# A change to a kernel

A Trainium2 kernel in raw Bass. Each change is traced through the code before it is run; then its result is given, and at the end why.

## The inputs

From the reference program:

~~~python
kernel_name = 'mk_flamingo_gated_d2_seqx_r8_74b1d4'
~~~

The reference program's inputs, by name, type and shape:

~~~text
x: float32 [4, 256, 256]
itok_BxS_13_99985: int32 [4, 256]
ctx_2048: float32 [4, 256, 256]
g_xattn: float32 [2]
g_ffn: float32 [2]
L0_ffn_w_gate: float32 [1024, 256]
L0_ffn_w_up: float32 [1024, 256]
L0_ffn_w_down: float32 [256, 1024]
L1_xattn_Wq: float32 [256, 2048]
L1_xattn_Wk: float32 [256, 2048]
L1_xattn_Wv: float32 [256, 2048]
L1_xattn_Wo: float32 [2048, 256]
L1_ffn_gate_w: float32 [32, 256]
L1_ffn_gate_bias: float32 [32]
L1_ffn_fc1_w: float32 [128, 256]
L1_ffn_fc2_w: float32 [256, 128]
L1_ffn_w1: float32 [32, 128, 128]
L1_ffn_w2: float32 [32, 128, 128]
L1_ffn_shared_up_w: float32 [512, 256]
L1_ffn_shared_down_w: float32 [256, 512]
~~~

## The kernel

This version passes the check below. Parts that the changes do not touch are left out, as marked.

~~~python
import concourse.bass as bass
from concourse import mybir
from contextlib import ExitStack
def flamingo_two_layer_kernel(nc, x, ids, ctx_t, g_xattn, g_ffn, w_gate_t, w_up_t, w_down_t,
                              w_blocks, w_tail, gate_w_t, gate_bias, fc1_t, fc2_t, ident_in, had_in, cw_scratch, k_scratch, v_scratch, out, batches):
    F32, F32R, BF16, I32 = mybir.dt.float32, mybir.dt.float32r, mybir.dt.bfloat16, mybir.dt.int32
    ALU, ACT, AX = mybir.AluOpType, mybir.ActivationFunctionType, mybir.AxisListType
    P = 128
    T, D = x.shape
    NB = batches
    S = T // NB
    NT = T // P
    DC = D // P
    NG = 2
    GN = NT // NG
    GT = T // NG
    GB = NB // NG
    INTER = w_gate_t.shape[1]
    IC = INTER // P
    NH = 4 * w_blocks.shape[1]
    NU = NG * NH
    E = gate_w_t.shape[1]
    NGRP, TOPG = 4, 2
    EG = E // NGRP
    SI = 4 * P
    SC = SI // P
    NI = NG * E
    LN_EPS, Q_EPS = 1e-5, 1e-5
    ROUTED_SCALE = 2.5
    TOK_PER_EXPERT = 12500 // NB
    ROUND = 12582912.0
    RSQRT_GUESS = float(0x5F3759DF - 2**31)
    QK_SCALE = float(P) ** -0.5
    W_COUNT = float(INTER * D)
    CW_LEAST = 1e-30
    ctx = ExitStack()
    with ctx:
        def sb(name, shape, dt=F32, where=None):
            return (where or ctx).enter_context(nc.sbuf_tensor(name, shape, dt))
        def sem(name):
            return ctx.enter_context(nc.semaphore(name))
# ... lines 42 to 54 left out
        ln_t = sb("ln_t", [P, NT])
        ln_i = sb("ln_i", [P, NT], I32)
        nmax = sb("nmax", [P, GB, 2])
        esum = sb("esum", [P, GB, 2])
        rsum = sb("rsum", [P, GB, 2])
        fc1_raw = sb("fc1_raw", [P, DC, P])
        fc1_hi = sb("fc1_hi", [P, DC, P], F32R)
        fc1_lo = sb("fc1_lo", [P, DC, P], F32R)
        fc2 = sb("fc2", [P, D])
        gw_raw = sb("gw_raw", [P, DC, E])
        gw_hi = sb("gw_hi", [P, DC, E], F32R)
        gw_lo = sb("gw_lo", [P, DC, E], F32R)
        gbias = sb("gbias", [P, E])
        before = sb("before", [P, NGRP, NGRP])
        cwT = [sb(f"cwT{g}", [P, P]) for g in range(NG)]
        early = ExitStack()
        cT_hi = sb("cT_hi", [P, DC, NB * S], F32R, early)
        cT_lo = sb("cT_lo", [P, DC, NB * S], F32R, early)
        kv_w_hi = [sb(f"kv_w_hi{i}", [P, 4 * D], F32R, early) for i in range(2)]
# ... lines 74 to 77 left out
        def head_weights(q, where):
            wq_hi[q] = sb(f"wq_hi{q}", [P, 4 * D], F32R, where)
            wq_lo[q] = sb(f"wq_lo{q}", [P, 4 * D], F32R, where)
            wo_hi[q] = sb(f"wo_hi{q}", [P, 4 * D], F32R, where)
            wo_lo[q] = sb(f"wo_lo{q}", [P, 4 * D], F32R, where)
        head_weights(1, early)
        region = ExitStack()
# ... lines 85 to 121 left out
        region = ExitStack()
# ... lines 123 to 137 left out
        region = ExitStack()
        def keep(*tensors):
            for t in tensors:
                n = 1
                for d in t.shape[1:]:
                    n *= d
                sb("under_" + t.name, [P, n], F32, region)
# ... lines 145 to 171 left out
        cwv = sb("cwv", [P, GN * E], F32, router)
        cwy = sb("cwy", [P, GN * E], F32, router)
        cwt = sb("cwt", [P, GN * E], F32, router)
        router.close()
        keep(wo_hi[0], wo_lo[0])
        e_r = [sb(f"e_r{i}", [P, GT], F32, region) for i in range(2)]
        e_hi = [sb(f"e_hi{i}", [P, GT], F32R, region) for i in range(3)]
        e_lo = [sb(f"e_lo{i}", [P, GT], F32R, region) for i in range(3)]
        e_sq = [sb(f"e_sq{i}", [P, GT], F32, region) for i in range(2)]
        yl = [sb(f"yl{g}", [P, GT], F32, region) for g in range(NG)]
        ex_hi, ex_lo = [None] * 2, [None] * 2
        ex_hi[0] = sb("ex_hi0", [P, 4 * D], F32R, region)
        ex_lo[0] = sb("ex_lo0", [P, 4 * D], F32R, region)
        for q in (2, 3):
            keep(wq_hi[q], wq_lo[q], wo_hi[q], wo_lo[q])
        xl_hi[1] = sb("xl_hi1", [P, GT], F32R, region)
        xl_lo[1] = sb("xl_lo1", [P, GT], F32R, region)
        ex_hi[1] = sb("ex_hi1", [P, 4 * D], F32R, region)
        ex_lo[1] = sb("ex_lo1", [P, 4 * D], F32R, region)
        e_hi.append(sb("e_hi3", [P, GT], F32R, region))
        e_lo.append(sb("e_lo3", [P, GT], F32R, region))
        region.close()
        ps = ctx.enter_context(nc.psum_tensor("ps", [P, 8, 512], F32))
        ld_const, ld_had, ld_ids, ld_gates = sem("ld_const"), sem("ld_had"), sem("ld_ids"), sem("ld_gates")
        ld_ctx = [sem(f"ld_ctx{g}") for g in range(NG)]
        ld_x = [sem(f"ld_x{g}") for g in range(NG)]
        ld_w = [sem(f"ld_w{i}") for i in range(3)]
        ld_small = sem("ld_small")
        ld_blk = [sem(f"ld_blk{i}") for i in range(2)]
        ld_k = [sem(f"ld_k{i}") for i in range(2)]
        ld_v = [sem(f"ld_v{i}") for i in range(2)]
# ... lines 203 to 238 left out
            sem("su_filled"), sem("su_relu"), sem("su_hi_done"), sem("su_taken"), sem("s_done"))
        sd_added = sem("sd_added")
        ln_counted, ln_ready = sem("ln_counted"), sem("ln_ready")
        sc_done, sbias_done, gtop_done, masked_done, left_done, wsel_done, wden_done = (
            sem("sc_done"), sem("sbias_done"), sem("gtop_done"), sem("masked_done"), sem("left_done"), sem("wsel_done"), sem("wden_done"))
        cw_ready, cwT_filled, cwT_done = sem("cw_ready"), sem("cwT_filled"), sem("cwT_done")
        up_filled, root_done, e_hi_done, e_sq_done, down_done = (
            sem("up_filled"), sem("root_done"), sem("e_hi_done"), sem("e_sq_done"), sem("down_done"))
        low_by_pool, low_by_dve = sem("low_by_pool"), sem("low_by_dve")
        yl_done, y4_filled, y4_taken = sem("yl_done"), sem("y4_filled"), sem("y4_taken")
        block = ctx.enter_context(nc.Block())
        Q_BANK, S_BANK, P_BANK, O_BANK, Y_BANK = [0, 1], [2, 3], [4, 5], 1, [6, 7]
        Y0_PAIR = [6, 0, 2, 6, 0, 2, 6, 0]
        UP_BANK = [2, 3, 4, 5]
        BLOCKS = [("K", 0), ("V", 0), ("K", 1), ("V", 1), ("K", 2), ("Q", 0), ("K", 3), ("O", 0), ("V", 2), ("Q", 1), ("V", 3),
                  ("O", 1), ("V", 0), ("Q", 2), ("K", 1), ("O", 2), ("V", 1), ("Q", 3), ("K", 2), ("V", 2), ("O", 3),
                  ("K", 3), ("V", 3), ("S", 0), ("D", 0)] + [("E", q) for q in range(E // 4)]
        STEP_OF_BLOCK = {0: 10, 1: 11, 2: 12, 3: 13, 4: 14, 5: 15, 7: 16, 8: 17, 9: 18, 11: 19, 12: 20, 13: 21, 15: 22,
                         22: 23, 24: 24, 27: 25, 30: 26, 31: 27}
        UNIT_OF_BLOCK = {0: 28, 4: 29, 6: 30, 9: 31, 10: 32}
        LOW_UNIT_OF_BLOCK = {1: 28, 4: 29, 6: 30, 9: 31, 10: 32}
        TASK_IN_STEP = {"m11": ("M", 0), "e11": ("M", 1), "e22": ("N", 0), "m23": ("N", 1), "e23": ("L", 0), "m24": ("X", 0),
                        "e24": ("U", 0), "m25": ("U", 1), "e25": ("U", 2), "m26": ("U", 3), "e30": ("C", 0)}
        TASK_IN_UNIT = {6: ("N", 0), 8: ("N", 1), 10: ("L", 0), 11: ("X", 0), 13: ("U", 0), 15: ("U", 1), 17: ("U", 2), 19: ("U", 3),
                        23: ("C", 0)}
        SHARED_DOWN = {3: (0, 0), 4: (0, 1), 5: (0, 2), 9: (0, 3), 61: (1, 0), 62: (1, 1), 63: (1, 2)}
        def result_at(n):
            return (0, slice(0, D)) if n == NT - 1 else (Y_BANK[n % GN // 2], slice(n % 2 * D, (n % 2 + 1) * D))
        def low_on_pool(i):
            return i in (1, 3, 6, 8, 10, 12, 27, 29, 31) if i < E else i % 3 == 1
        def lows(i, on_pool):
            return sum(low_on_pool(k) == on_pool for k in range(i + 1))
        UNITS, SLOT, SLOT_ENDS = [], {}, {}
# ... lines 272 to 278 left out
        NF = len(UNITS)
        FILLS = {"s0": 3, "s1": 1, "a11": 1, "y2": 1, "y6": 4, "u0": 2, "g1": 1, "u1": 3, "f0": 3, "g2": 1, "f1": 2, "d4": 0, "d5": 1, "c6": 1, "d6": 2}
        FRONT_UNITS = sum(FILLS.values())
# ... lines 282 to 284 left out
        FILL_AT = {}
        for key, n in FILLS.items():
            FILL_AT[key] = range(sum(map(len, FILL_AT.values())), sum(map(len, FILL_AT.values())) + n)
        def fills(key):
            return FILL_AT.get(key, ())
        def fill_bank(k):
            if k in FILL_AT["y2"] or k in FILL_AT["y6"]:
                return 4 + k % 2
            if k < FRONT_UNITS:
                return k % 2
            key = slots[k - FRONT_UNITS]
            return 5 if key == "e0" else 1 if key[0] == "m" else 0
        def units_of(u, what):
            g, quad = u // NH, u % NH // 4
            return [k for k, (kind, q, n, half, j) in enumerate(UNITS)
                    if kind == what and q == quad and half == g and (kind == "V" or n == u % 4)]
        def is_raw(u, what):
            return units_of(u, what)[0] < FRONT_UNITS
        def raws(u, what):
            return sum(is_raw(v, what) for v in range(u + 1))
        def stores_into(b, k):
            return sum(1 if i < FRONT_UNITS else 2 for i in range(b, k + 1, 4))
        STAGES = [("G", 0), ("U", 0), ("H", 2), ("C", 3), ("F", 1), ("D", 3)]
        FFN = [("Q", 0)]
# ... lines 309 to 346 left out
        def _(sp):
            def load_context(g):
                s = slice(g * GT, (g + 1) * GT)
                sp.dma_start(cT_raw[:, :, s], ctx_t[:, s].rearrange("(c p) n -> p c n", p=P)).then_inc(ld_ctx[g], 16)
            def load_block(j):
                kind, quad = BLOCKS[j]
                if j >= 2:
                    sp.wait_ge(blk_done, j - 1)
                src = w_blocks["KVQO".index(kind), quad] if kind in "KVQO" else w_tail["SDE".index(kind) + quad]
                sp.dma_start(blk_raw[j % 2][:, :], src).then_inc(ld_blk[j % 2], 16)
# ... lines 357 to 363 left out
            sp.dma_start(ids_col[:, :], ids.rearrange("(n p) -> p n", p=P),
                         allow_slow_non_contiguous=True).then_inc(ld_ids, 16)
            sp.dma_start(gl[:, 0:2], g_xattn.rearrange("(a t) -> a t", a=1).broadcast_to([P, 2])).then_inc(ld_gates, 16)
            sp.dma_start(gl[:, 2:4], g_ffn.rearrange("(a t) -> a t", a=1).broadcast_to([P, 2])).then_inc(ld_gates, 16)
# ... lines 368 to 373 left out
            sp.dma_start(gw_raw[:, :, :], gate_w_t.rearrange("(c p) n -> p c n", p=P)).then_inc(ld_small, 16)
            sp.dma_start(fc2[:, :], fc2_t).then_inc(ld_small, 16)
            sp.dma_start(gbias[:, :], gate_bias.rearrange("(a t) -> a t", a=1).broadcast_to([P, E])).then_inc(ld_small, 16)
            def store(key):
# ... lines 378 to 430 left out
            def store_weights(g):
                sp.wait_ge(cwT_done, g + 1)
                for j in range(GN):
                    sp.dma_start(scratch[:, g, j, :], cwT[g][j * E:(j + 1) * E, :]).then_inc(cw_stored, 16)
                sp.wait_ge(cw_stored, 16 * GN * (g + 1))
            def load_row(i):
                g, e = i // E, i % E
                if i >= 4:
                    sp.wait_ge(root_done, i - 3)
                sp.dma_start(cw_row[i % 4][:, :], cw_scratch[e:e + 1, g * GT:(g + 1) * GT].broadcast_to([P, GT])).then_inc(ld_cw[i % 4], 16)
# ... lines 441 to 452 left out
                        load_row(i)
            def store_out(g, n0, n1):
                t0, t1 = g * GN + n0, g * GN + n1
                sp.wait_ge(y4_taken, t1)
                sp.dma_start(out[t0 * P:t1 * P, :].rearrange("(n p) d -> p n d", p=P), xr[:, t0:t1, :]).then_inc(out_stored, 16)
            for i in range(4, NI):
                if i == E:
                    store_weights(1)
                load_row(i)
                if i - 4 in UNIT_OF_BLOCK and UNIT_OF_BLOCK[i - 4] + 1 < len(BLOCKS):
                    load_block(UNIT_OF_BLOCK[i - 4] + 1)
                if i == E + 14:
                    store_out(0, 0, GN)
            store_out(1, 0, 2)
            store_out(1, 2, 3)
            store_out(1, 3, GN)
            sp.wait_ge(out_stored, 16 * 4)
        @block.gpsimd
        def _(pool):
            steps = [0]
            def own(ins):
                steps[0] += 1
                ins.then_inc(pool_step, 1)
                pool.wait_ge(pool_step, steps[0])
            nc.gpsimd.memset(ones[:, :], 1.0).then_inc(set_up, 1)
            def block_low(j):
                pool.wait_ge(blk_hi_done, j + 1)
                hi, lo = block_parts(j)
                nc.gpsimd.tensor_tensor(lo[:, :], blk_raw[j % 2][:, :], hi[:, :].bitcast(F32), ALU.subtract).then_inc(blk_done, 1)
            def key_low(u):
                if u < NU and is_raw(u, "K"):
                    pool.wait_ge(k_hi_done, raws(u, "K"))
                    k = k_hl[u % 2]
                    nc.gpsimd.tensor_tensor(k[:, 1, :], k[:, 1, :].bitcast(F32), k[:, 0, :].bitcast(F32), ALU.subtract).then_inc(k_done, 1)
            def value_low(u):
                if u < NU and is_raw(u, "V"):
                    pool.wait_ge(v_hi_done, raws(u, "V"))
                    v = v_hl[u % 2]
                    nc.gpsimd.tensor_tensor(v[:, 1, :], v[:, 1, :].bitcast(F32), v[:, 0, :].bitcast(F32), ALU.subtract).then_inc(v_done, 1)
            pool.wait_ge(blk_hi_done, 1)
            for n in range(4):
# ... lines 494 to 500 left out
            for i in range(3):
# ... lines 502 to 505 left out
                own(nc.gpsimd.tensor_scalar(wraw[i][:, :], wraw[i][:, :], ROUND + 1.0, ROUND - 1.0, ALU.min, ALU.max))
                nc.gpsimd.tensor_scalar(wq8[i][:, :], wraw[i][:, :], -ROUND, 1.0, ALU.add, ALU.mult).then_inc(w_ternary, 1)
            nc.gpsimd.memset(before[:, :, :], 0.0).then_inc(set_up, 1)
            pool.wait_ge(set_up, 2)
            for a in range(1, NGRP):
                last = nc.gpsimd.memset(before[:, a, 0:a], 1.0)
            last.then_inc(set_up, 1)
            pool.wait_ge(ld_small, 64)
            nc.gpsimd.tensor_copy(gw_hi[:, :, :], gw_raw[:, :, :])
            own(nc.gpsimd.tensor_copy(fc1_hi[:, :, :], fc1_raw[:, :, :]))
            nc.gpsimd.tensor_tensor(gw_lo[:, :, :], gw_raw[:, :, :], gw_hi[:, :, :].bitcast(F32), ALU.subtract)
            nc.gpsimd.tensor_tensor(fc1_lo[:, :, :], fc1_raw[:, :, :], fc1_hi[:, :, :].bitcast(F32), ALU.subtract).then_inc(small_split, 1)
            pool.wait_ge(scales_ready, 1)
            block_low(2)
            block_low(3)
            for n in range(NT):
                pool.wait_ge(inner_done, n + 1)
                if n:
                    pool.wait_ge(fly_done, n)
                half = INTER // 2
                src = inner[:, n % 2, :]
                nc.gpsimd.tensor_tensor(fly[:, 0:half], src[:, 0:half], src[:, half:INTER], ALU.add)
                nc.gpsimd.tensor_tensor(fly[:, half:INTER], src[:, 0:half], src[:, half:INTER], ALU.subtract).then_inc(fly_step, 1)
                pool.wait_ge(fly_step, n + 1)
                f = fly[:, :].rearrange("p (a two c) -> p a two c", a=2, two=2)
                d = src.rearrange("p (a two c) -> p a two c", a=2, two=2)
                nc.gpsimd.tensor_tensor(d[:, :, 0], f[:, :, 0], f[:, :, 1], ALU.add)
                nc.gpsimd.tensor_tensor(d[:, :, 1], f[:, :, 0], f[:, :, 1], ALU.subtract).then_inc(fly_done, 1)
                if n == 0:
                    block_low(4)
# ... lines 536 to 547 left out
            def normalise(u, b):
                pool.wait_ge(rsum_done, GB * u + b + 1)
                nc.gpsimd.tensor_tensor(probs[:, b, :, :], probs[:, b, :, :],
                                        rsum[:, b, :].unsqueeze(2).to_broadcast([P, 2, S]), ALU.mult).then_inc(probs_done, 1)
            def shared_low(n):
                pool.wait_ge(su_taken, n + 1)
                nc.gpsimd.tensor_tensor(s_lo[:, n % SC, :], s_sq[:, n % 2, :], s_hi[:, n % SC, :].bitcast(F32), ALU.subtract)\
                    .then_inc(s_done, 1)
            G = nc.gpsimd
            def newton(v, y, t):
                own(G.tensor_tensor(t, y, y, ALU.mult))
                own(G.tensor_tensor(t, t, v, ALU.mult))
                own(G.tensor_scalar(t, t, 0.5, -1.5, ALU.mult, ALU.add))
                return G.tensor_tensor(y, t, y, ALU.mult)
            def norm_factors(g, n):
                c = slice(g * GN, (g + 1) * GN)
                v, y, t = ln_v[:, c], ln_y[:, c], ln_t[:, c]
                pool.wait_ge(ln_counted, n)
                own(G.tensor_scalar(v, mv[:, c, 1], LN_EPS, None, ALU.add))
                own(G.tensor_scalar(y.bitcast(I32), v.bitcast(I32), -0.5, RSQRT_GUESS, ALU.mult, ALU.add))
                own(newton(v, y, t))
                own(newton(v, y, t))
                newton(v, y, t).then_inc(ln_ready, 1)
            def biased(g):
                pool.wait_ge(sc_done, g + 1)
                G.tensor_tensor(sbias[:, :, :], sc[:, :, :], gbias[:, :].unsqueeze(1).to_broadcast([P, GN, E]), ALU.add)\
                    .then_inc(sbias_done, 1)
# ... lines 575 to 590 left out
                def per_group(m):
                    return m[:, :, :].rearrange("p n q -> p (n q)").unsqueeze(2).to_broadcast([P, GN * NGRP, EG])
                def by_group(m):
                    return m[:, :, :].rearrange("p n (q k) -> p (n q) k", k=EG)
# ... lines 595 to 597 left out
            def choose(g):
                pool.wait_ge(left_done, g + 1)
                own(G.tensor_tensor(sel[:, :, :], masked[:, :, :], left[:, :, :], ALU.subtract))
                own(G.tensor_scalar(sel[:, :, :], sel[:, :, :], 0.0, None, ALU.is_gt))
                G.tensor_tensor(wsel[:, :, :], sel[:, :, :], sc[:, :, :], ALU.mult).then_inc(wsel_done, 1)
            def roots_begin(g):
                pool.wait_ge(wden_done, g + 1)
                own(G.tensor_tensor(cw[:, :, :], wsel[:, :, :], wden[:, :].unsqueeze(2).to_broadcast([P, GN, E]), ALU.mult))
                own(G.tensor_scalar(cwv[:, :], cw_flat, CW_LEAST, None, ALU.max))
                own(G.tensor_scalar(cwy[:, :].bitcast(I32), cwv[:, :].bitcast(I32), -0.5, RSQRT_GUESS, ALU.mult, ALU.add))
            def roots_step():
                own(newton(cwv[:, :], cwy[:, :], cwt[:, :]))
            def roots_end():
                G.tensor_tensor(cw_flat, cw_flat, cwy[:, :], ALU.mult).then_inc(cw_ready, 1)
# ... lines 612 to 644 left out
            def expert_low(i):
                if i >= NI or not low_on_pool(i):
                    return
                pool.wait_ge(e_sq_done, i + 1)
                if i == 3:
                    pool.wait_ge(y2_filled, 2 * NG)
                if i >= 4:
                    pool.wait_ge(down_done, i - 3)
                nc.gpsimd.tensor_tensor(e_lo[i % 4][:, :], e_sq[i % 2][:, :], e_hi[i % 4][:, :].bitcast(F32), ALU.subtract)\
                    .then_inc(low_by_pool, 1)
# ... lines 655 to 679 left out
        def _(act):
            def norm_hi(k, g, bank):
                act.wait_ge(hT_filled, k * NG + g + 1)
                nc.scalar.activation(hT_hi[:, :, g * GT:(g + 1) * GT], ps[:, bank:bank + 2, :], ACT.Copy).then_inc(hT_hi_done, 1)
            def block_high(j):
                act.wait_ge(ld_blk[j % 2], 16 * (j // 2 + 1))
                if j in SLOT:
                    earlier = [m for m in SLOT if m < j and SLOT[m] == SLOT[j]]
                    if earlier:
                        act.wait_ge(kv_filled, SLOT_ENDS[earlier[-1]])
                elif BLOCKS[j][0] == "S":
                    act.wait_ge(kv_filled, NF)
                elif j >= UNIT_OF_BLOCK[0]:
                    act.wait_ge(y2_filled, 4)
                nc.scalar.activation(block_parts(j)[0][:, :], blk_raw[j % 2][:, :], ACT.Copy).then_inc(blk_hi_done, 1)
            def take(key):
                for k in fills(key):
                    act.wait_ge(kv_filled, k + 1)
                    if k >= 4:
                        act.wait_ge(kv_stored[k % 4], 16 * stores_into(k % 4, k - 1))
                    if k < FRONT_UNITS:
                        nc.scalar.activation(kv_out[k % 4][:, :].bitcast(F32), ps[:, fill_bank(k), :], ACT.Copy).then_inc(kv_taken, 1)
                    else:
                        nc.scalar.activation(kv_hi[k % 4][:, :], ps[:, fill_bank(k), :], ACT.Copy).then_inc(kv_hi_done, 1)
# ... lines 704 to 714 left out
            def sum_weight(i):
                act.wait_ge(ld_w[i], 16)
                return nc.scalar.activation(wq8[i][:, :], wraw[i][:, :], ACT.Abs, accum_out=wsum[:, i:i + 1])
            def first_expert(g):
                act.wait_ge(a_filled, NB * g + 1)
                nc.scalar.activation(a_sel[:, g, :, :], ps[:, 2:4, :], ACT.Copy).then_inc(a_first_copied, 1)
# ... lines 721 to 730 left out
            for g in range(NG):
# ... lines 732 to 737 left out
                act.wait_ge(z_ready, g + 1)
                nc.scalar.activation(z_hi[:, g, :, :], a_sel[:, g, :, :], ACT.Copy).then_inc(z_hi_done, 1)
            take("y2")
            take("y6")
            block_high(2)
            def tokens_back(g):
                act.wait_ge(q1T_filled, g + 1)
                b = pair_of["Q", g]
                nc.scalar.activation(qT[:, g, :, :], ps[:, b:b + 2, :], ACT.Copy, bias=-ROUND).then_inc(q1T_done, 1)
            def key_high(u):
                if u < NU and is_raw(u, "K"):
                    act.wait_ge(ld_k[u % 2], 16 * (u // 2 + 1))
                    nc.scalar.activation(k_hl[u % 2][:, 0, :], k_hl[u % 2][:, 1, :].bitcast(F32), ACT.Copy).then_inc(k_hi_done, 1)
            def value_high(u):
                if u < NU and is_raw(u, "V"):
                    act.wait_ge(ld_v[u % 2], 16 * (u // 2 + 1))
                    nc.scalar.activation(v_hl[u % 2][:, 0, :], v_hl[u % 2][:, 1, :].bitcast(F32), ACT.Copy).then_inc(v_hi_done, 1)
            def query_high(u):
                act.wait_ge(q_filled, u + 1)
                nc.scalar.activation(qT_hi[u % 2][:, :], ps[:, Q_BANK[u == 1], :], ACT.Copy, scale=QK_SCALE).then_inc(q_hi_done, 1)
            tokens_back(0)
            for i in range(NT + 3):
# ... lines 760 to 770 left out
                if 0 <= i - 3 < NT:
                    act.wait_ge(q2T_filled, i - 2)
                    b = pair_of["C", i - 3]
                    nc.scalar.activation(q2T[:, :, :], ps[:, b:b + 2, :], ACT.Copy, bias=-ROUND).then_inc(q2T_done, 1)
                if 0 <= i - 1 < NT:
                    act.wait_ge(fT_filled, i)
                    b = pair_of["F", i - 1]
                    nc.scalar.activation(fT_hi[:, :, :], ps[:, b:b + 2, :], ACT.Copy).then_inc(fT_hi_done, 1)
                if i == 1:
                    take("f0")
# ... lines 781 to 807 left out
            def exponent(u, b):
                act.wait_ge(max_done, GB * u + b + 1)
                for t in range(2):
                    last = nc.scalar.activation(probs[:, b, t, :], ps[:, S_BANK[b], t * S:(t + 1) * S], ACT.Exp,
                                                bias=nmax[:, b, t:t + 1], accum_out=esum[:, b, t:t + 1])
                last.then_inc(exp_done, 1)
            def probs_high(u, b):
                act.wait_ge(p_filled, GB * u + b + 1)
                nc.scalar.activation(pT_hi[:, b, :, :].rearrange("p k q -> p (k q)"), ps[:, P_BANK[b], :], ACT.Copy).then_inc(p_hi_done, 1)
            def output_high(u):
                act.wait_ge(o_filled, u + 1)
                nc.scalar.activation(oT_hi[u % 2][:, :], ps[:, O_BANK, :], ACT.Copy).then_inc(o_hi_done, 1)
            def norm_chunk_high(g, c, bank, n):
                act.wait_ge(hT_filled, n)
                nc.scalar.activation(hT_hi[:, c, g * GT:(g + 1) * GT], ps[:, bank, :], ACT.Copy).then_inc(hT_hi_done, 1)
            def logits_exp(g, bank):
                act.wait_ge(logit_filled, g + 1)
                nc.scalar.activation(sc[:, :, :].rearrange("p n e -> p (n e)"), ps[:, bank, 0:GN * E], ACT.Exp, scale=-1.0)\
                    .then_inc(logit_exp, 1)
            def latent_high(g, bank):
                act.wait_ge(xl_filled, g + 1)
                if g == 0:
                    for b in range(4):
                        act.wait_ge(kv_stored[b], 16 * stores_into(b, NF - 1))
                nc.scalar.activation(xl_hi[g][:, :], ps[:, bank, :], ACT.Copy).then_inc(xl_hi_done, 1)
            def shared_high(n):
                act.wait_ge(su_relu, n + 1)
                if n >= SC:
                    act.wait_ge(sd_added, GN)
                nc.scalar.activation(s_hi[:, n % SC, :], s_sq[:, n % 2, :], ACT.Square).then_inc(su_hi_done, 1)
                nc.scalar.activation(s_sq[:, n % 2, :], s_sq[:, n % 2, :], ACT.Square).then_inc(su_taken, 1)
            def weights_back(g, bank):
                act.wait_ge(cwT_filled, g + 1)
                nc.scalar.activation(cwT[g][:, :], ps[:, bank, 0:P], ACT.Copy).then_inc(cwT_done, 1)
            def take_task(g, task, bank):
                kind, n = task
                if kind == "M":
                    norm_chunk_high(1, n, bank, 2 * NG + n)
                elif kind == "N":
                    norm_chunk_high(g, n, bank, 2 * NG + 2 + 2 * g + n)
                elif kind == "L":
                    logits_exp(g, bank)
                elif kind == "X":
                    latent_high(g, bank)
                elif kind == "C":
                    weights_back(g, bank)
# ... lines 854 to 878 left out
            def expert_square(i):
# ... lines 880 to 888 left out
                if i >= 2 and low_on_pool(i - 2):
                    act.wait_ge(low_by_pool, lows(i - 2, True))
                nc.scalar.activation(e_sq[i % 2][:, :], e_r[i % 2][:, :], ACT.Square).then_inc(e_sq_done, 1)
            for i in range(3):
                expert_square(i)
            for i in range(NI):
                expert_square(i + 3)
                if i in TASK_IN_UNIT:
                    take_task(1, TASK_IN_UNIT[i], 1)
                if i in (15, 17, 19, 21):
                    shared_high(SC + (i - 15) // 2)
                if i == E + 1:
                    act.wait_ge(down_done, E)
                    nc.scalar.activation(yl[0][:, :], ps[:, 0, :], ACT.Copy).then_inc(yl_done, 2)
                if i in UNIT_OF_BLOCK:
                    block_high(UNIT_OF_BLOCK[i])
            act.wait_ge(down_done, NI)
            for half in range(2):
                s = slice(half * 2 * P, (half + 1) * 2 * P)
                nc.scalar.activation(yl[1][:, s], ps[:, 1, s], ACT.Copy).then_inc(yl_done, 1)
        @block.vector
        def _(dve):
            steps = [0]
            V = nc.vector
            def own(ins):
                steps[0] += 1
                ins.then_inc(dve_step, 1)
                dve.wait_ge(dve_step, steps[0])
            def stats(n):
                return V.bn_stats(st[:, n, :], xr[:, n, :])
            def factors_begin(t0, t1):
                for n in range(t0, t1):
                    last = V.bn_aggr(mv[:, n, :], st[:, n, :])
                own(last)
                v, y = ln_v[:, t0:t1], ln_y[:, t0:t1]
                own(V.tensor_scalar(v, mv[:, t0:t1, 1], LN_EPS, None, ALU.add))
                own(V.tensor_scalar(ln_i[:, t0:t1], v.bitcast(I32), 1, None, ALU.logical_shift_right))
                own(V.tensor_scalar(y.bitcast(I32), ln_i[:, t0:t1], -1.0, RSQRT_GUESS, ALU.mult, ALU.add))
            def newton(t0, t1, count):
                v, y, t = ln_v[:, t0:t1], ln_y[:, t0:t1], ln_t[:, t0:t1]
                for _ in range(count):
                    own(V.scalar_tensor_tensor(t, y, 0.5, y, ALU.mult, ALU.mult))
                    own(V.tensor_tensor(t, t, v, ALU.mult))
                    own(V.scalar_tensor_tensor(y, t, 1.5, y, ALU.subtract, ALU.mult))
            def factors(t0, t1):
                factors_begin(t0, t1)
                newton(t0, t1, 3)
            def scaled(g):
                for n in range(g * GN, (g + 1) * GN):
                    last = V.tensor_scalar(h[:, n, :], xr[:, n, :], mv[:, n, 0:1], ln_y[:, n:n + 1], ALU.subtract, ALU.mult)
                return last
            def norm(g, counted=0):
                for n in range(g * GN + counted, (g + 1) * GN):
                    last = stats(n)
                own(last)
                factors(g * GN, (g + 1) * GN)
                return scaled(g)
            def norm_lo(k, g, bank):
                dve.wait_ge(hT_hi_done, k * NG + g + 1)
                s = slice(g * GT, (g + 1) * GT)
                V.tensor_tensor(hT_lo[:, :, s], ps[:, bank:bank + 2, :], hT_hi[:, :, s].bitcast(F32), ALU.subtract).then_inc(hT_done, 1)
            def context_low(g):
                s = slice(g * GT, (g + 1) * GT)
                dve.wait_ge(ctx_hi_done, g + 1)
                V.tensor_tensor(cT_lo[:, :, s], cT_raw[:, :, s], cT_hi[:, :, s].bitcast(F32), ALU.subtract).then_inc(ctx_done, 1)
            context_low(0)
            dve.wait_ge(ld_x[0], 16)
# ... lines 956 to 959 left out
            for c, (hi_done, done) in enumerate(((first_hi_done, first_T_done), (hT_hi_done, hT_done))):
                dve.wait_ge(hi_done, 1)
                V.tensor_tensor(hT_lo[:, c, 0:GT], ps[:, 6 + c, :], hT_hi[:, c, 0:GT].bitcast(F32), ALU.subtract).then_inc(done, 1)
                if c == 0:
                    stats(GN + 2)
# ... lines 965 to 974 left out
            def gates_and_means():
                dve.wait_ge(tanh_done, 1)
                own(V.tensor_scalar(tgm[:, :, :], tgm[:, :, :], tg[:, 0:1], None, ALU.mult))
                dve.wait_ge(wtot_filled, 1)
                own(V.tensor_scalar(wmean[:, :], ps[:, 7, 0:3], 1.0 / W_COUNT, Q_EPS, ALU.mult, ALU.max))
                V.tensor_scalar(fdown[:, :], wmean[:, 2:3], tg[:, 2:3], 1.0 / 128.0, ALU.mult, ALU.mult)
                V.reciprocal(wscale[:, :], wmean[:, :]).then_inc(wscale_done, 1)
            for g in range(NG):
# ... lines 983 to 999 left out
                dve.wait_ge(z_hi_done, g + 1)
                V.tensor_tensor(z_lo[:, g, :, :], a_sel[:, g, :, :], z_hi[:, g, :, :].bitcast(F32), ALU.subtract).then_inc(z_done, 1)
            def add_experts(tiles, counted=None):
                before = {}
# ... lines 1004 to 1036 left out
            def query_low(u):
                dve.wait_ge(q_hi_done, u + 1)
                V.scalar_tensor_tensor(qT_lo[u % 2][:, :], ps[:, Q_BANK[u == 1], :], QK_SCALE, qT_hi[u % 2][:, :].bitcast(F32),
                                       ALU.mult, ALU.subtract).then_inc(q_done, 1)
            def probs_low(u, b):
                dve.wait_ge(p_hi_done, GB * u + b + 1)
                V.tensor_tensor(pT_lo[:, b, :, :].rearrange("p k q -> p (k q)"), ps[:, P_BANK[b], :],
                                pT_hi[:, b, :, :].rearrange("p k q -> p (k q)").bitcast(F32), ALU.subtract).then_inc(p_done, 1)
            def output_low(u):
                dve.wait_ge(o_hi_done, u + 1)
                V.tensor_tensor(oT_lo[u % 2][:, :], ps[:, O_BANK, :], oT_hi[u % 2][:, :].bitcast(F32), ALU.subtract).then_inc(o_done, 1)
            def take_max(u, b):
                dve.wait_ge(s_filled, GB * u + b + 1)
                V.tensor_reduce(nmax[:, b, :], ps[:, S_BANK[b], :].rearrange("p (t k) -> p t k", t=2), AX.X, ALU.max,
                                negate=True).then_inc(max_done, 1)
            def invert_sum(u, b):
                dve.wait_ge(exp_done, GB * u + b + 1)
                V.reciprocal(rsum[:, b, :], esum[:, b, :]).then_inc(rsum_done, 1)
            def add_attention(n):
                dve.wait_ge(y2_filled, n // 2 + 1)
                V.scalar_tensor_tensor(xr[:, n, :], ps[:, Y_BANK[n % GN // 2], (n % 2) * D:(n % 2 + 1) * D], tg[:, 1:2],
                                       xr[:, n, :], ALU.mult, ALU.add).then_inc(y2_taken, 1)
            def count(n):
                dve.wait_ge(y2_taken, n + 1)
                return stats(n)
            def aggregate(g):
                for n in range(g * GN, (g + 1) * GN):
                    last = V.bn_aggr(mv[:, n, :], st[:, n, :])
                last.then_inc(ln_counted, 1)
            def normalise(k, tiles):
                dve.wait_ge(ln_ready, k + tiles[0] // GN)
                for n in tiles:
                    last = V.tensor_scalar(h[:, n, :], xr[:, n, :], mv[:, n, 0:1], ln_y[:, n:n + 1], ALU.subtract, ALU.mult)
                return last
            def fill_low(key):
                for k in fills(key):
                    dve.wait_ge(kv_hi_done, k + 1 - FRONT_UNITS)
                    V.tensor_tensor(kv_out[k % 4][:, :], ps[:, fill_bank(k), :], kv_hi[k % 4][:, :].bitcast(F32),
                                    ALU.subtract).then_inc(kv_split, 1)
            def norm_chunk_low(g, c, bank, n):
                dve.wait_ge(hT_hi_done, n)
                s = slice(g * GT, (g + 1) * GT)
                V.tensor_tensor(hT_lo[:, c, s], ps[:, bank, :], hT_hi[:, c, s].bitcast(F32), ALU.subtract).then_inc(hT_done, 1)
            def latent_low(g, bank):
                dve.wait_ge(xl_hi_done, g + 1)
                V.tensor_tensor(xl_lo[g][:, :], ps[:, bank, :], xl_hi[g][:, :].bitcast(F32), ALU.subtract).then_inc(xl_done, 1)
            def shared_relu(n, bank):
                dve.wait_ge(su_filled, n + 1)
                if n >= 2:
                    dve.wait_ge(s_done, n - 1)
                elif n == 0:
                    for b in range(4):
                        dve.wait_ge(kv_stored[b], 16 * stores_into(b, NF - 1))
                V.tensor_scalar(s_sq[:, n % 2, :], ps[:, bank, :], 0.0, None, ALU.max).then_inc(su_relu, 1)
            def scores_of_experts(g):
                dve.wait_ge(logit_exp, g + 1)
                flat = sc[:, :, :].rearrange("p n e -> p (n e)")
                own(V.tensor_scalar(flat, flat, 1.0, None, ALU.add))
                V.reciprocal(flat, flat).then_inc(sc_done, 1)
            def best_of_groups(g, tiles):
                dve.wait_ge(sbias_done, g + 1)
                for n in tiles:
                    for q in range(NGRP):
                        last = V.max(gtop[:, n * NGRP + q, :], sbias[:, n, q * EG:(q + 1) * EG])
                return last
            def best_experts(g):
                dve.wait_ge(masked_done, g + 1)
                for n in range(GN):
                    last = V.max(top8[:, n, :], masked[:, n, :])
                own(last)
                for n in range(GN):
                    last = V.match_replace(left[:, n, :], top8[:, n, :], masked[:, n, :], -3.4e38)
                last.then_inc(left_done, 1)
            def weight_sum(g):
                dve.wait_ge(wsel_done, g + 1)
                own(V.tensor_reduce(wden[:, :], wsel[:, :, :], AX.X, ALU.add))
                own(V.reciprocal(wden[:, :], wden[:, :]))
                V.scalar_tensor_tensor(wden[:, :], wden[:, :], ROUTED_SCALE - 1.0, wden[:, :], ALU.mult, ALU.add).then_inc(wden_done, 1)
# ... lines 1115 to 1137 left out
            for i in range(NT + 3):
# ... lines 1139 to 1160 left out
                if 0 <= i - 1 < NT:
# ... lines 1162 to 1164 left out
                    V.tensor_tensor(fT_lo[:, :, :].rearrange("p c t -> p (c t)"), ps[:, b:b + 2, :].rearrange("p a n -> p (a n)"),
                                    fT_hi[:, :, :].rearrange("p c t -> p (c t)").bitcast(F32), ALU.subtract).then_inc(fT_done, 1)
                if 0 <= i - 3 < NT:
                    n = i - 3
# ... lines 1169 to 1242 left out
            def root(i):
                if i >= NI:
                    return
                dve.wait_ge(up_filled, i + 1)
                dve.wait_ge(ld_cw[i % 4], 16 * (i // 4 + 1))
                if i >= 2:
                    dve.wait_ge(e_sq_done, i - 1)
                V.scalar_tensor_tensor(e_r[i % 2][:, :], ps[:, UP_BANK[i % 4], :], 0.0, cw_row[i % 4][:, :],
                                       ALU.max, ALU.mult).then_inc(root_done, 1)
            def expert_low(i):
                if i >= NI or low_on_pool(i):
                    return
                dve.wait_ge(e_sq_done, i + 1)
                if i >= 4:
                    dve.wait_ge(down_done, i - 3)
                V.tensor_tensor(e_lo[i % 4][:, :], ps[:, UP_BANK[i % 4], :], e_hi[i % 4][:, :].bitcast(F32), ALU.subtract)\
                    .then_inc(low_by_dve, 1)
            def add_result(n):
                dve.wait_ge(y4_filled, n // 2 + 1 if n < NT - 1 else NT // 2 + 1)
                bank, s = result_at(n)
                V.scalar_tensor_tensor(xr[:, n, :], ps[:, bank, s], tg[:, 3:4],
                                       xr[:, n, :], ALU.mult, ALU.add).then_inc(y4_taken, 1)
            for i in range(3):
                root(i)
                if i >= 1:
                    expert_low(i - 1)
            for i in range(NI):
# ... lines 1270 to 1292 left out
                    normalise(2, range(GN + 2, NT)).then_inc(h_ready, 1)
                elif i == 11:
                    scores_of_experts(1)
                elif i == 12:
                    best_of_groups(1, range(GN)).then_inc(gtop_done, 1)
                elif i == 15:
                    best_experts(1)
                elif i == 17:
                    weight_sum(1)
                elif i == E + 5:
                    add_result(0)
                    add_result(1)
                elif i == E + 6:
                    add_result(2)
                    add_result(3)
            for n in range(GN, NT):
                add_result(n)
        @block.tensor
        def _(pe):
            mm = nc.tensor.matmul
            def product(dst, lhs, rhs, first=True, last=True, check=True):
                (l_hi, l_lo), (r_hi, r_lo) = lhs, rhs
                kw = {} if check else {"skip_group_check": True}
                mm(dst, l_lo, r_hi, start=first, stop=False, **kw)
                mm(dst, l_hi, r_lo, start=False, stop=False, **kw)
                return mm(dst, l_hi, r_hi, start=False, stop=last, **kw)
            def both(hi, lo, *at):
                return hi[at], lo[at]
            A = slice(None)
            def transpose_norm(k, g, bank):
                pe.wait_ge(h_ready, k * NG + g + 1)
                for c in range(DC):
                    for j in range(GN):
                        last = nc.tensor.transpose(ps[:, bank + c, j * P:(j + 1) * P], h[:, g * GN + j, c * P:(c + 1) * P], ident)
                    if k == 0 and g == 0 and c == 0:
                        last.then_inc(first_T_filled, 1)
                last.then_inc(hT_filled, 1)
# ... lines 1330 to 1367 left out
            def query(u):
                g, quad, n = u // NH, u % NH // 4, u % 4
                pe.wait_ge(hT_done, 2 * NG + 1 if g else NG + 1)
                pe.wait_ge(blk_done, BLOCKS.index(("Q", quad)) + 1)
                if u < 2:
                    pe.wait_ge(kv_taken, FRONT_UNITS)
# ... lines 1374 to 1399 left out
            def probs_back(u, b):
                pe.wait_ge(probs_done, GB * u + b + 1)
                if u:
                    pe.wait_ge(p_done, GB * (u - 1) + b + 1)
                else:
                    wait_freed(last_user[4])
                    pe.wait_ge(kv_split, FILL_AT["e0"][-1] + 1 - FRONT_UNITS)
                for k in range(2):
                    for t in range(2):
                        last = nc.tensor.transpose(ps[:, P_BANK[b], k * S + t * P:k * S + (t + 1) * P],
                                                   probs[:, b, t, k * P:(k + 1) * P], ident)
                last.then_inc(p_filled, 1)
            def output(u, b):
# ... lines 1413 to 1427 left out
                if b == GB - 1:
                    last.then_inc(o_filled, 1)
            def add_head(u, half):
                head, quad = u % NH, u % NH // 4
                if head == 0:
                    if u == 0:
                        wait_freed(last_user[6])
                    else:
                        pe.wait_ge(y2_taken, 2 * (half + 1))
                pe.wait_ge(blk_done, BLOCKS.index(("O", quad)) + 1)
                pe.wait_ge(o_done, u + 1)
                at = slice(u % 4 * D, (u % 4 + 1) * D)
# ... lines 1440 to 1449 left out
            def wait_freed(user):
                done = user[1] + 1
                if user[0] == "N":
                    done += NG
                pe.wait_ge(freed[user[0]], done)
# ... lines 1455 to 1519 left out
            for g in range(NG):
                if g:
                    pe.wait_ge(hT_done, 2)
                for e in range(NB):
# ... lines 1524 to 1542 left out
                    if g == 0 and e == 3:
                        pe.wait_ge(set_up, 1)
                        pe.wait_ge(wsum_done, 1)
                        pe.wait_ge(hT_done, 2)
                        mm(ps[:, 7, 0:3], ones[:, :], wsum[:, :], start=True, stop=True).then_inc(wtot_filled, 1)
                    if g == 1 and e == 1:
                        fill_units("a11")
# ... lines 1550 to 1617 left out
            def step_task(key):
                if key in TASK_IN_STEP:
                    u = int(key[1:])
                    if key[0] == "e":
                        pe.wait_ge(q_done, min(u + 3, NU))
                    else:
                        pe.wait_ge(o_done, u - 1)
                    do_task(0, TASK_IN_STEP[key], 1 if key[0] == "m" else 0)
            def expert_weights(i, second):
                e = i % E
                j = BLOCKS.index(("E", e // 4))
                at = second * 4 * P + e % 4 * P
                return j, both(*block_parts(j), A, slice(at, at + P))
            def up(i):
# ... lines 1632 to 1638 left out
                if i >= 4:
                    pe.wait_ge(root_done, i - 3)
                    if not low_on_pool(i - 4):
                        pe.wait_ge(low_by_dve, lows(i - 4, False))
                elif i < 2:
                    pe.wait_ge(exp_done, GB * (NU - 1) + i + 1)
                else:
                    pe.wait_ge(p_done, GB * (NU - 1) + i - 1)
                product(ps[:, UP_BANK[i % 4], :], w, both(xl_hi[g], xl_lo[g], A, A)).then_inc(up_filled, 1)
            def down(i):
                g = i // E
                if i == 0:
                    pe.wait_ge(q_done, NU)
                elif i == E:
                    pe.wait_ge(cwT_done, NG)
                j, w = expert_weights(i, 1)
                pe.wait_ge(low_by_pool if low_on_pool(i) else low_by_dve, lows(i, low_on_pool(i)))
                product(ps[:, g, :], w, both(e_hi[i % 4], e_lo[i % 4], A, A), i % E == 0, i % E == E - 1, check=False).then_inc(down_done, 1)
            def shared_down(g, n):
                j = BLOCKS.index(("D", 0))
                if n == 0:
                    pe.wait_ge(s_done, SC * (g + 1))
                    pe.wait_ge(blk_done, j + 1)
                    if g:
                        pe.wait_ge(y4_taken, GN)
                    else:
                        pe.wait_ge(y2_taken, NT)
                bank, at = result_at(g * GN + n)
                for c in range(SC):
                    last = product(ps[:, bank, at], both(s_hi, s_lo, A, c, slice(n * P, (n + 1) * P)),
                                   both(*block_parts(j), A, slice(c * D, (c + 1) * D)), c == 0 and at.start == 0, False, check=False)
                last.then_inc(sd_added, 1)
            def routed_out(g, n):
                pe.wait_ge(yl_done, 2 * g + n // 2 + 1)
                bank, at = result_at(g * GN + n)
                ends = n % 2 == 1 or g * GN + n == NT - 2
                last = mm(ps[:, bank, at], yl[g][:, n * P:(n + 1) * P], fc2[:, :], start=False, stop=ends, skip_group_check=True)
                if ends:
                    last.then_inc(y4_filled, 1)
            for u in range(NU + 2):
                for b in range(GB):
                    if u < NU:
                        scores(u, b)
                    if 1 <= u <= NU:
                        probs_back(u - 1, b)
                    if b == 0:
# ... lines 1685 to 1717 left out
def kernel(**inputs):
# ... lines 1719 to 1722 left out
    B, S, D = a["x"].shape
    T, P = B * S, 128
    heads = a["L1_xattn_Wq"].shape[1] // P
    def by_head(w):
        return w.reshape(D // P, P, heads // 4, 4, P).transpose(2, 1, 3, 0, 4).reshape(heads // 4, P, 4 * D)
    def by_rows(w):
        return w.reshape(-1, P, w.shape[1]).transpose(1, 0, 2).reshape(P, -1)
    def by_four(w):
        return w.reshape(-1, 4, *w.shape[1:]).transpose(0, 3, 1, 2).reshape(len(w) // 4, P, -1)
# ... lines 1732 to 1758 left out
    args = [nc.dram_tensor(k, v.shape, mybir.dt.from_np(v.dtype), kind="ExternalInput").ap() for k, v in arrays.items()]
    experts = a["L1_ffn_gate_w"].shape[0]
    scratch = nc.dram_tensor("cw_scratch", (experts, T), mybir.dt.float32, kind="Internal").ap()
    k_scratch = nc.dram_tensor("k_scratch", (2, heads, P, 2, T // 2), mybir.dt.float32, kind="Internal").ap()
    v_scratch = nc.dram_tensor("v_scratch", (2, heads, P, 2, T // 2 // P, P), mybir.dt.float32, kind="Internal").ap()
    out = nc.dram_tensor("out", (T, D), mybir.dt.float32, kind="ExternalOutput").ap()
# ... lines 1765 to 1768 left out
~~~

## The check

Each version is built for the chip and then run in the instruction-level simulator with its race detector on. The run must end, and the outputs must be finite and agree with the reference within bounds. A version can fail by a data race, a semaphore race, a deadlock, NaN or inf, wrong values, a read of memory that it has not written, or a refusal by the build. The simulator fills memory that was never written with NaN and refuses most reads of bytes that still belong to an earlier tile. The race detector takes semaphore waits and drains, with what follows from them, as order. Queue order serves between TensorE's matmuls and transposes, except in the row-tile case below; on another engine it does not order a compute instruction's write after an earlier compute instruction's read, whatever the distance. It also counts as data races, when nothing orders them, two engines on one PSUM bank and 32-partition quadrant, reads included; two matmuls from different row tiles of one tiling mode into one bank and quadrant; and two Pool instructions in which different Q7 cores both read or both write the same 16 partitions, the cores being counted from each operand's start partition. A wait on an engine's compute instruction covers its earlier compute instructions. Most reads of SBUF or PSUM bytes last written under another tensor's name are refused, padding included.

## Change 1, to the kernel above

~~~diff
--- before.py
+++ after.py
@@ -61,6 +61,8 @@
         fc1_hi = sb("fc1_hi", [P, DC, P], F32R)
         fc1_lo = sb("fc1_lo", [P, DC, P], F32R)
         fc2 = sb("fc2", [P, D])
+        fc2_hi = sb("fc2_hi", [P, D], F32R)
+        fc2_lo = sb("fc2_lo", [P, D], F32R)
         gw_raw = sb("gw_raw", [P, DC, E])
         gw_hi = sb("gw_hi", [P, DC, E], F32R)
         gw_lo = sb("gw_lo", [P, DC, E], F32R)
@@ -178,7 +180,7 @@
         e_hi = [sb(f"e_hi{i}", [P, GT], F32R, region) for i in range(3)]
         e_lo = [sb(f"e_lo{i}", [P, GT], F32R, region) for i in range(3)]
         e_sq = [sb(f"e_sq{i}", [P, GT], F32, region) for i in range(2)]
-        yl = [sb(f"yl{g}", [P, GT], F32, region) for g in range(NG)]
+        yl_hi = [sb(f"yl_hi{g}", [P, GT], F32R, region) for g in range(NG)]
         ex_hi, ex_lo = [None] * 2, [None] * 2
         ex_hi[0] = sb("ex_hi0", [P, 4 * D], F32R, region)
         ex_lo[0] = sb("ex_lo0", [P, 4 * D], F32R, region)
@@ -190,6 +192,7 @@
         ex_lo[1] = sb("ex_lo1", [P, 4 * D], F32R, region)
         e_hi.append(sb("e_hi3", [P, GT], F32R, region))
         e_lo.append(sb("e_lo3", [P, GT], F32R, region))
+        yl_lo = [sb(f"yl_lo{g}", [P, GT], F32R, region) for g in range(NG)]
         region.close()
         ps = ctx.enter_context(nc.psum_tensor("ps", [P, 8, 512], F32))
         ld_const, ld_had, ld_ids, ld_gates = sem("ld_const"), sem("ld_had"), sem("ld_ids"), sem("ld_gates")
@@ -245,7 +248,7 @@
         up_filled, root_done, e_hi_done, e_sq_done, down_done = (
             sem("up_filled"), sem("root_done"), sem("e_hi_done"), sem("e_sq_done"), sem("down_done"))
         low_by_pool, low_by_dve = sem("low_by_pool"), sem("low_by_dve")
-        yl_done, y4_filled, y4_taken = sem("yl_done"), sem("y4_filled"), sem("y4_taken")
+        yl_hi_done, yl_done, y4_filled, y4_taken = sem("yl_hi_done"), sem("yl_done"), sem("y4_filled"), sem("y4_taken")
         block = ctx.enter_context(nc.Block())
         Q_BANK, S_BANK, P_BANK, O_BANK, Y_BANK = [0, 1], [2, 3], [4, 5], 1, [6, 7]
         Y0_PAIR = [6, 0, 2, 6, 0, 2, 6, 0]
@@ -255,8 +258,9 @@
                   ("K", 3), ("V", 3), ("S", 0), ("D", 0)] + [("E", q) for q in range(E // 4)]
         STEP_OF_BLOCK = {0: 10, 1: 11, 2: 12, 3: 13, 4: 14, 5: 15, 7: 16, 8: 17, 9: 18, 11: 19, 12: 20, 13: 21, 15: 22,
                          22: 23, 24: 24, 27: 25, 30: 26, 31: 27}
-        UNIT_OF_BLOCK = {0: 28, 4: 29, 6: 30, 9: 31, 10: 32}
-        LOW_UNIT_OF_BLOCK = {1: 28, 4: 29, 6: 30, 9: 31, 10: 32}
+        UNIT_OF_BLOCK = {0: 28, 6: 29, 7: 30, 10: 31, 16: 32}
+        LOW_UNIT_OF_BLOCK = {1: 28, 6: 29, 7: 30, 10: 31, 16: 32}
+        LOAD_AT_ROW = {4: 29, 8: 30, 13: 31, 16: 32}
         TASK_IN_STEP = {"m11": ("M", 0), "e11": ("M", 1), "e22": ("N", 0), "m23": ("N", 1), "e23": ("L", 0), "m24": ("X", 0),
                         "e24": ("U", 0), "m25": ("U", 1), "e25": ("U", 2), "m26": ("U", 3), "e30": ("C", 0)}
         TASK_IN_UNIT = {6: ("N", 0), 8: ("N", 1), 10: ("L", 0), 11: ("X", 0), 13: ("U", 0), 15: ("U", 1), 17: ("U", 2), 19: ("U", 3),
@@ -459,8 +463,8 @@
                 if i == E:
                     store_weights(1)
                 load_row(i)
-                if i - 4 in UNIT_OF_BLOCK and UNIT_OF_BLOCK[i - 4] + 1 < len(BLOCKS):
-                    load_block(UNIT_OF_BLOCK[i - 4] + 1)
+                if i in LOAD_AT_ROW:
+                    load_block(LOAD_AT_ROW[i])
                 if i == E + 14:
                     store_out(0, 0, GN)
             store_out(1, 0, 2)
@@ -512,8 +516,10 @@
             last.then_inc(set_up, 1)
             pool.wait_ge(ld_small, 64)
             nc.gpsimd.tensor_copy(gw_hi[:, :, :], gw_raw[:, :, :])
+            nc.gpsimd.tensor_copy(fc2_hi[:, :], fc2[:, :])
             own(nc.gpsimd.tensor_copy(fc1_hi[:, :, :], fc1_raw[:, :, :]))
             nc.gpsimd.tensor_tensor(gw_lo[:, :, :], gw_raw[:, :, :], gw_hi[:, :, :].bitcast(F32), ALU.subtract)
+            nc.gpsimd.tensor_tensor(fc2_lo[:, :], fc2[:, :], fc2_hi[:, :].bitcast(F32), ALU.subtract)
             nc.gpsimd.tensor_tensor(fc1_lo[:, :, :], fc1_raw[:, :, :], fc1_hi[:, :, :].bitcast(F32), ALU.subtract).then_inc(small_split, 1)
             pool.wait_ge(scales_ready, 1)
             block_low(2)
@@ -899,13 +905,13 @@
                     shared_high(SC + (i - 15) // 2)
                 if i == E + 1:
                     act.wait_ge(down_done, E)
-                    nc.scalar.activation(yl[0][:, :], ps[:, 0, :], ACT.Copy).then_inc(yl_done, 2)
+                    nc.scalar.activation(yl_hi[0][:, :], ps[:, 0, :], ACT.Copy).then_inc(yl_hi_done, 2)
                 if i in UNIT_OF_BLOCK:
                     block_high(UNIT_OF_BLOCK[i])
             act.wait_ge(down_done, NI)
             for half in range(2):
                 s = slice(half * 2 * P, (half + 1) * 2 * P)
-                nc.scalar.activation(yl[1][:, s], ps[:, 1, s], ACT.Copy).then_inc(yl_done, 1)
+                nc.scalar.activation(yl_hi[1][:, s], ps[:, 1, s], ACT.Copy).then_inc(yl_hi_done, 1)
         @block.vector
         def _(dve):
             steps = [0]
@@ -1257,6 +1263,10 @@
                     dve.wait_ge(down_done, i - 3)
                 V.tensor_tensor(e_lo[i % 4][:, :], ps[:, UP_BANK[i % 4], :], e_hi[i % 4][:, :].bitcast(F32), ALU.subtract)\
                     .then_inc(low_by_dve, 1)
+            def routed_low(g, half):
+                dve.wait_ge(yl_hi_done, 2 * g + half + 1)
+                s = slice(half * 2 * P, (half + 1) * 2 * P)
+                V.tensor_tensor(yl_lo[g][:, s], ps[:, g, s], yl_hi[g][:, s].bitcast(F32), ALU.subtract).then_inc(yl_done, 1)
             def add_result(n):
                 dve.wait_ge(y4_filled, n // 2 + 1 if n < NT - 1 else NT // 2 + 1)
                 bank, s = result_at(n)
@@ -1299,12 +1309,17 @@
                     best_experts(1)
                 elif i == 17:
                     weight_sum(1)
+                elif i == E + 2:
+                    routed_low(0, 0)
+                    routed_low(0, 1)
                 elif i == E + 5:
                     add_result(0)
                     add_result(1)
                 elif i == E + 6:
                     add_result(2)
                     add_result(3)
+            routed_low(1, 0)
+            routed_low(1, 1)
             for n in range(GN, NT):
                 add_result(n)
         @block.tensor
@@ -1672,7 +1687,8 @@
                 pe.wait_ge(yl_done, 2 * g + n // 2 + 1)
                 bank, at = result_at(g * GN + n)
                 ends = n % 2 == 1 or g * GN + n == NT - 2
-                last = mm(ps[:, bank, at], yl[g][:, n * P:(n + 1) * P], fc2[:, :], start=False, stop=ends, skip_group_check=True)
+                last = product(ps[:, bank, at], both(yl_hi[g], yl_lo[g], A, slice(n * P, (n + 1) * P)), both(fc2_hi, fc2_lo, A, A),
+                               False, ends, check=False)
                 if ends:
                     last.then_inc(y4_filled, 1)
             for u in range(NU + 2):
~~~

### Trace

1. Hunks in order.
- `fc2_hi`, `fc2_lo`: new F32R SBUF tensors [P, D], outside any region.
- `yl[g]` becomes `yl_hi[g]`, F32R, same size and place in `region`.
- `yl_lo[g]`: two new [P, GT] F32R tensors at the end of `region`.
- New semaphore `yl_hi_done`.
- `UNIT_OF_BLOCK` and `LOW_UNIT_OF_BLOCK` keys move for blocks 29 to 32; new `LOAD_AT_ROW`.
- SP loads blocks 29 to 32 at rows 4, 8, 13, 16; touches `blk_raw`, `ld_blk`, `blk_done`, `root_done`.
- Pool splits `fc2` into `fc2_hi` and `fc2_lo`.
- ACT copies banks 0 and 1 into `yl_hi` and raises `yl_hi_done`.
- New DVE `routed_low` reads `ps[:, g, s]` and `yl_hi`, writes `yl_lo`, raises `yl_done`.
- DVE calls `routed_low(0, ·)` at i == E + 2 and `routed_low(1, ·)` after the loop.
- `routed_out` becomes a three-matmul `product`.

2. Sizes. `BLOCKS` has 25 entries before the E blocks and the last index used is 32, so E // 4 = 8, E = 32, NI = 64. `ps[:, g, :]` has 512 columns, so GT = 512, GN = 4, NT = 8. `result_at` puts two D-wide results in one bank, so D = 256. Expert quad q is block 25 + q: block 29 serves experts 16 to 19, block 30 serves 20 to 23, block 31 serves 24 to 27, block 32 serves 28 to 31.

3. Pool split. `pool.wait_ge(ld_small, 64)` precedes the copy, and `fc2` is one of the `ld_small` loads. The `fc2_hi` copy sits before `own(...fc1_hi...)`, and a wait on an engine's compute instruction covers its earlier compute instructions, so the subtraction reads a finished `fc2_hi`. All operands start at partition 0, so each Q7 core keeps its own 16 partitions. `fc2_lo` is written before the instruction that raises `small_split`. Pool's later `.then_inc(low_by_pool, 1)`, which PE waits on in `down(1)`, also covers it. Both operands are in SBUF, legal for Pool.

4. Block schedule: can SP, ACT and Pool form a cycle? `load_row(i)` waits `root_done >= i - 3`; `load_block(j)` waits `blk_done >= j - 1`, that is `block_low(j - 2)`.
- Block 29 loads after row 4 and needs block 27 split, done at step 25 of `STEP_OF_BLOCK`. The old code also loaded 29 at i = 4.
- Block 30 loads after row 8 and needs `block_low(28)` at Pool unit 1. ACT takes it at unit 7, after `expert_square(10)`, which needs root(10) and row 10. Row 10 is behind load 30 on SP, and load 30 needs only unit 1.
- Block 31 loads after row 13 and needs `block_low(29)` at unit 6. ACT takes it at unit 10, after `expert_square(13)`; row 13 was issued just before. Row 13 needs root(9), up(9) and rows up to 9, none of which need block 31.
- Block 32 loads after row 16 and needs `block_low(30)` at unit 7. ACT takes it at unit 16, after `expert_square(19)`. That needs up(19) and block 29, split at unit 6.

The `blk_raw[j % 2]` reuse is closed by `sp.wait_ge(blk_done, j - 1)`. Each block is split at least ten units before its first expert, so no cycle appears. The destination of `block_high` comes from `block_parts`, which is left out; the writes only move later and the `y2_filled` wait stays.

5. Group 0, bank 0. ACT reads `ps[:, 0, :]` at i = 33 after `down_done >= 32` and raises `yl_hi_done` to 2 in a single step. `routed_low(0, 0)` waits for 1 and `routed_low(0, 1)` for 2, and both are met by that one increment. DVE therefore reads bank 0 only after ACT's single read has finished. `yl_done` goes to 1, then 2, matching `routed_out` waits 1, 1, 2, 2. The next printed writer of bank 0 is `shared_down(1, 3)`, since `result_at(7)` gives bank 0. Its predecessor `shared_down(1, 0)` at unit 61 waits `y4_taken >= 4`, raised by `add_result` on DVE after `routed_low(0, ·)`, so the write follows the reads. The cycle question closes too: DVE at unit 34 needs ACT at unit 33, which needs `expert_square(36)` and root(36). The DVE prologue runs three roots ahead, which puts root(36) at unit 33; the loop head itself is left out.

6. Group 1, bank 1. ACT's tail:
`act.wait_ge(down_done, NI)`, then for half 0 and half 1,
`nc.scalar.activation(yl_hi[1][:, s], ps[:, 1, s], ACT.Copy).then_inc(yl_hi_done, 1)`.
Half 0 reads columns 0:256 and takes the semaphore to 3. Half 1 reads columns 256:512 and takes it to 4, with no wait between the two.
`routed_low(1, 0)` waits `yl_hi_done >= 2*1 + 0 + 1 = 3` and then reads `ps[:, 1, 0:256]` on all 128 partitions.

Is that DVE read ordered against ACT's half-1 read of the same bank? Forward: DVE waits only for 3, which half 0 alone supplies. Its earlier waits come before the tail: the latest are `e_sq_done` in `root` and `expert_low`, raised by ACT instructions issued before the two copies. Backward: ACT's half 1 has only `down_done >= 64` in front of it, which was raised before DVE's read could start, and it waits on nothing that `routed_low` raises. No edge exists either way. The Trainium skill, "PSUM — Partial Sum Buffer", states that two engines on one bank and quadrant collide, reads against reads included, even at disjoint columns. The check counts that case as a data race. Before the change no DVE read of bank 1 stood here: PE waited on `yl_done` and read only SBUF `yl`. The pair ACT half 1 and `routed_low(1, 0)` is an unordered bank conflict on bank 1.

7. `routed_low(1, 1)` waits for 4 and is ordered after both ACT reads. `yl_done` reaches 3, then 4, matching `routed_out(1, n)` waits 3, 3, 4, 4. All increments of each semaphore come from one engine in queue order, so no semaphore race arises.

8. `product` in `routed_out`. All three matmuls have `start=False`, only the last carries `stop=ends`, and `check=False` gives `skip_group_check` as before. They add onto the `shared_down` sums in the same columns. Operands are F32R on both sides, the stationary is 128 columns and the moving is 256, within one bank. `yl_hi` is covered through DVE's wait on `yl_hi_done`, and every `yl_lo` column is written under its own name before `yl_done` releases the read.

9. Space and aliasing. `fc2_hi` and `fc2_lo` add 2 × 1 KiB per partition and `yl_lo` adds 2 × 2 KiB at the end of `region`. The total cannot be formed, because the allocations are largely left out. The bytes under `yl_lo` belong to an earlier region that is also left out. Their first write is at unit 34, after `root(0)` waited on `up_filled`, which follows `exp_done` of the last attention unit. Router tensors of group 1 were last used around unit 23, and row 32 depends on that through `cwT_done`.

10. Weighing. The build could refuse for space before any run, but the printed lines do not show that. The rescheduled blocks show no cycle, and group 0 is closed by the increment of 2. The conflict of step 6 has no ordering edge on any schedule, so the race detector should meet it at the tail of the run whatever the timing. The forecast is a data race on PSUM bank 1 between ACT's second copy and `routed_low(1, 0)`.

Verdict before the run: it fails with a data race (chance of passing: 5 in 100).

### Result

The version failed with a data race.

~~~text
PsumBankConflict: PSUM bank conflict (core 0): DVE READ(ps) and the earlier Activation READ(ps) both use PSUM bank 1, partitions 0-31, and nothing orders them: the earlier instruction is Activation instruction #589 and engine DVE is only synchronized with Activation instructions through #588.
Prior Instruction I-2645 : ACT Activation out=[dt.float32r@yl_hi1_set+256:[[512, 128], [1, 256]]] in=[dt.float32@ps_set+768:[[4096, 128], [1, 256]], 0, 1, 0] func=ActivationFunctionType.Copy  update:S[yl_hi_done]++1
Current Instruction I-4348 : DVE TensorTensor wait:S[yl_hi_done]>=3 out=[dt.float32r@yl_lo1_set:[[512, 128], [1, 256]]] in=[dt.float32@ps_set+512:[[4096, 128], [1, 256]], dt.float32@yl_hi1_set:[[512, 128], [1, 256]]] op=AluOpType.subtract  update:S[yl_done]++1
~~~

## Trying a fix

Step 6 found this: Activation #589 is the half-1 copy of `ps` columns 256 to 511 in bank 1, while DVE's `yl_hi_done>=3` reaches only half 0, #588. `routed_low` must wait for both reads; one wait count covers both groups.

~~~diff
--- before.py
+++ after.py
@@ -1265,5 +1265,5 @@
                     .then_inc(low_by_dve, 1)
             def routed_low(g, half):
-                dve.wait_ge(yl_hi_done, 2 * g + half + 1)
+                dve.wait_ge(yl_hi_done, 2 * (g + 1))
                 s = slice(half * 2 * P, (half + 1) * 2 * P)
                 V.tensor_tensor(yl_lo[g][:, s], ps[:, g, s], yl_hi[g][:, s].bitcast(F32), ALU.subtract).then_inc(yl_done, 1)
~~~

Group 0 now waits for 2, which its one copy supplies; group 1 waits for 4, supplied by both tail copies. Neither copy waits on DVE's low halves, so no cycle forms. `yl_done` still counts 1 to 4. The build had passed and the run reached the tail, so space and the block schedule look sound. The remaining risk is a fault in the final products or outputs, including bytes under `yl_lo1`, which the stop had hidden. Chance of passing: 90 in 100.

The patched version passed the check.

The pass confirms the cause and that no second fault stood behind it for the check; the patched version was not run on a chip. The patch cures the fault: DVE's bank 1 reads now follow both ACT copies. It gives up only the overlap of the first subtraction with the second copy, which was the conflict itself. Group 0 is unchanged in effect, since one increment supplies its 2. Every part of the change stays.

## Why change 1 failed

The rule stands in the check's description: two engines on one bank and quadrant are a data race when nothing orders them, two reads included; and the Trainium skill, "PSUM — Partial Sum Buffer", states that two engines that access one bank and quadrant at the same time collide, two reads included. Before the change the split copy was harmless, because `yl_done` released PE, which read only the SBUF tensor `yl`.

A chip would be harmed when the reads overlap: the page reports status 1004 and wrong data for colliding readers.

The trace in hindsight. The trace's forecast was right, and step 6, which decided it, holds. One detail of step 4 is likely false: `STEP_OF_BLOCK`, like `UNIT_OF_BLOCK`, has the block as its value, so block 27 stands at step 31 (`31: 27`), not at step 25; the verdict does not rest on it. Step 9 left the space total and the bytes under `yl_lo` open; the build accepted the kernel, and the patched version keeps those allocations and passes. That pass also settles, for the check only, the block schedule of step 4 and the group 0 order of step 5. Steps 4, 5 and 9 rested partly on left-out lines: `block_parts`, `expert_square`, the DVE loop head and the earlier regions. The trace named no second fault, and the run of the patched version showed none.

To carry over. When a change adds a second engine's access to a PSUM bank which another engine accesses in several pieces, check that each piece in the same quadrant is ordered before or after the new access, not only the piece with the same columns. Here that takes a wait value which counts both pieces; a piece that itself waits for the new access would be ordered too. Unordered accesses to disjoint columns of one bank and quadrant can still collide.
